# minGRU layer followed by a top-1 routed mixture of experts

A Trainium2 kernel in raw Bass, and a series of changes to it. Each change is traced through the code, then its result is given.

The kernel runs B = 8 sequences of S = 512 tokens through a gated recurrent scan, then layer normalization, top-1 expert routing, a two-layer expert network and a second normalization. Each engine has its own program in one block, and explicit semaphores order the engines and the DMAs. The tensor engine does the gate, routing and expert matmuls, ScalarE the sigmoids and part of the normalizations, and Vector the scans and routing arithmetic. Pool adds inputs for the first sequences, builds four of the one-hot `ohB` tiles and issues the gathers by index. Routing works on two groups of TG = 16 token tiles; the sync engine stores expert rows and, from the entries of `NORM_TILES`, the finished tiles of `y`.

## The inputs

The reference program's inputs, by name, type and shape:

~~~text
L0_attn_x: float32 [8, 512, 128]
L0_attn_Wz: float32 [128, 128]
L0_attn_bz: float32 [128]
L0_attn_Wh: float32 [128, 128]
L0_attn_bh: float32 [128]
L0_ffn_w_red: float32 [128, 16]
L0_ffn_wg: float32 [8, 16]
L0_ffn_W1: float32 [8, 128, 256]
L0_ffn_b1: float32 [8, 256]
L0_ffn_W2: float32 [8, 256, 128]
L0_ffn_b2: float32 [8, 128]
~~~

## The kernel

This version passes the check below. Parts that the changes do not touch are left out, as marked.

~~~python
import concourse.bass as bass
from concourse import mybir
from contextlib import ExitStack
B, S, C = 8, 512, 128
E, H, R = 8, 256, 16
P = 128
N = B * S
TB = S // P
G = 2
BG = B // G
TG = BG * TB
NG = TG * P
SG = (NG + E * (P - 1)) // P
MAIN = TG + E // 2
REST = SG - MAIN
QG = MAIN // 2
Q = G * QG
assert MAIN % 4 == 0
LN_EPS = 1e-5
NORM_MIN = 1e-4
CF_IDENT = 0
CF_DESC = CF_IDENT + P
CF_RESET = CF_DESC + TG * E
CF_TILE_E = CF_RESET + TG * E
CF_END = CF_TILE_E + SG * E
GW_WZ, GW_WH, GW_BZ, GW_BH, GW_END = 0, C, 2 * C, 2 * C + 1, 2 * C + 2
RW_RED, RW_WG, RW_END = 0, C, C + E
CB_BEFORE = 0
CB_ONES = CB_BEFORE + P
CB_END = CB_ONES + P
assert NG <= 2048
CH_SLOT = 0
CH_TILE = CH_SLOT + P
CH_TOKEN = CH_TILE + TG * SG
CH_END = CH_TOKEN + TG * SG
def build_mingru_top1_moe(nc, xT_d, gate_w_d, router_w_d, w1_d, b1_d, w2_d, b2_d, cf_d, cb_d, ch_d, out_d):
    f32, f16, bf16, i32, u32 = mybir.dt.float32, mybir.dt.float16, mybir.dt.bfloat16, mybir.dt.int32, mybir.dt.uint32
    ALU = mybir.AluOpType
    ACT = mybir.ActivationFunctionType
    AX = mybir.AxisListType
    x1_dram = [nc.dram_tensor(f"x1_rows_{g}", (NG, C), f32).ap() for g in range(G)]
    o_dram = [nc.dram_tensor(f"expert_out_rows_{g}", (SG * P, C), f32).ap() for g in range(G)]
    ctx = ExitStack()
    with ctx:
        def sb(name, shape, dt=f32):
            return ctx.enter_context(nc.sbuf_tensor(name, shape, dt))
        def sem(name):
            return ctx.enter_context(nc.semaphore(name))
# ... lines 49 to 130 left out
        bank = [ctx.enter_context(nc.psum_tensor(f"bank{i}", [P, 512], f32)) for i in range(8)]
# ... lines 132 to 134 left out
        RANK, COUNT, TABLE = 0, 128, 160
# ... lines 136 to 161 left out
        sgap_done, sig_done, score_done = sem("score_gap_done"), sem("score_sigmoids_done"), sem("score_done")
        sc = sem("score_chain")
        xg_done = [sem(f"x_gathered_{i}") for i in range(4)]
        xT_done, xgT_done, up_done, gelu_done = sem("x_transposed"), sem("xgT_copied"), sem("up_done"), sem("gelu_done")
        w1x_first, w1x_done, down_done, o_done = sem("w1_of_first_tiles_copied"), sem("w1_of_tiles_copied"), sem("down_done"), sem("o_copied")
        o_stored = [sem(f"o_stored_{g}") for g in range(G)]
        rest_zero, o_zeroed = sem("rest_zero"), [sem(f"o_rest_zeroed_{g}") for g in range(G)]
        r_x, r_xT, r_xgT, r_w1, r_up, r_gelu, r_down, r_o, r_stored = ([sem(f"rest_{n}_{g}") for g in range(G)] for n in (
            "x_gathered", "x_transposed", "xgT_copied", "w1_copied", "up_done", "gelu_done", "down_done", "o_copied", "o_stored"))
        og_done = [sem(f"o_gathered_{i}") for i in range(4)]
        res_done, st2_done, mv2_done, rstd2_done = sem("residual_done"), sem("stats2_done"), sem("mean_var2_done"), sem("rstd2_done")
        eps_ready, dev2_done = sem("eps_ready"), sem("deviations2_done")
        nmr2_done = sem("mean_rstd2_done")
        y_done, y_last, out_stored = sem("y_done"), sem("last_y_done"), sem("out_stored")
        LAG = 2
        VECTOR_ADDS = range(BG - 1, B)
        POOL_ADDS = range(BG - 1)
        added = lambda s: (s_late, VECTOR_ADDS.index(s) + 1) if s in VECTOR_ADDS else (s_done, POOL_ADDS.index(s) + 1)
        first_tile = lambda q: (q // QG) * SG + 2 * (q % QG)
        tok = lambda s: slice(s * S, (s + 1) * S)
        tiles = lambda s: slice(s * TB, (s + 1) * TB)
        landed = lambda q: 32 * (q // 4 + 1)
        POOL_TILES = lambda g: 4 if g == 0 else 0
        NORM_TILES = [(t, t + TB) for t in range(0, B * TB - TB, TB)]
        NORM_TILES += [(B * TB - TB, B * TB - TB // 2), (B * TB - TB // 2, B * TB)]
        table_base = lambda g: g * (TG - POOL_TILES(0))
        def used_tiles(engine, eng, g):
            eng.wait_ge(texp_done, g + 1)
            _, used = nc.values_load_multi_w_load_instructions(
                texp[0:1, g, SG:SG + 1], engines=[engine], min_val=0, max_val=SG,
                skip_runtime_bounds_check_because="VectorE's count is between TG and SG")
            return used[0]
        def rest_experts(engine, g):
            _, e = nc.values_load_multi_w_load_instructions(
                texp[0:1, g, MAIN:SG], engines=[engine], min_val=0, max_val=E - 1,
                skip_runtime_bounds_check_because="VectorE takes the minimum with E - 1 of a count that is never negative")
            return e
        block = ctx.enter_context(nc.Block())
        @block.sync
        def _(sp):
# ... lines 202 to 204 left out
            for s in range(1, B):
# ... lines 206 to 208 left out
                if s == 3:
                    sp.dma_start(cb[:, :], cb_d).then_inc(ld_cb, 16)
                    sp.dma_start(ch[:, :], ch_d).then_inc(ld_ch, 16)
            sp.dma_start(w1[:, :].rearrange("c (e h) -> c e h", e=E), w1_d.rearrange("e c h -> c e h")).then_inc(ld_w1, 16)
            sp.dma_start(w2[:, :, :, :], w2_d.rearrange("e (k p) c -> p e k c", p=P)).then_inc(ld_w2, 16)
# ... lines 214 to 229 left out
            def store_pair(q):
                g, a = q // QG, 2 * (q % QG)
                sp.wait_ge(o_done, q + 1)
                sp.dma_start(o_dram[g][a * P:(a + 2) * P, :].rearrange("(t p) c -> p t c", p=P),
                             osb[:, first_tile(q):first_tile(q) + 2, :]).then_inc(o_stored[g], 16)
            def store_rest(g):
                with sp.If(used_tiles(mybir.EngineType.SP, sp, g) > MAIN):
                    sp.wait_ge(o_zeroed[g], 16)
                    for i in range(REST):
                        sp.wait_ge(r_o[g], i + 1)
                        sp.dma_start(o_dram[g][(MAIN + i) * P:(MAIN + i + 1) * P, :], osb[:, g * SG + MAIN + i, :]).then_inc(r_stored[g], 16)
            def store_out(t, n):
                if t + n < B * TB:
                    sp.wait_ge(y_done, t + n)
                else:
                    sp.wait_ge(y_last, n)
                sp.dma_start(out_d[t * P:(t + n) * P, :].rearrange("(t p) c -> p t c", p=P), y[:, t:t + n, :]).then_inc(out_stored, 16)
            for q in range(Q):
                store_pair(q)
            for g in range(G):
                store_rest(g)
            for a, b in NORM_TILES:
                store_out(a, b - a)
            sp.wait_ge(out_stored, 16 * (B + 1))
        @block.tensor
        def _(pe):
            ident = cf[:, CF_IDENT:CF_IDENT + P]
            def gates(s):
                if s == 0:
                    pe.wait_ge(ld_gate, 16)
                pe.wait_ge(ld_x[s], 16)
                if s >= 2:
                    pe.wait_ge(z_done, s - 1)
                    pe.wait_ge(cand_done, s - 1)
                nc.tensor.matmul(pre_ps[s % 2][:, :], wh, xT[:, tok(s)], start=True, stop=True).then_inc(pre_done, 1)
                nc.tensor.matmul(k_ps[s % 2][:, :], wz, xT[:, tok(s)], start=True, stop=True).then_inc(k_done, 1)
            def router_weights():
                pe.wait_ge(rt_dve, 4)
                nc.tensor.matmul(route_ps[:, 0:E], ones16[:, :], wg_sq[:, :], start=True, stop=True)
                nc.tensor.matmul(route_ps[:, E:2 * E], wredc[:, :], wgT, start=True, stop=True).then_inc(rt_pe, 1)
            def to_tokens(s):
                if s >= 2:
                    pe.wait_ge(s_kept, s - 1)
                for j in range(TB):
                    last = nc.tensor.transpose(s_ps[s % 2][:, j * P:(j + 1) * P], sT[:, s % RING4, j * P:(j + 1) * P], ident)
                last.then_inc(stok_done, 1)
            def logits(s):
                if s == 0:
                    pe.wait_ge(router_ready, 1)
                if s % BG == 0 and s:
                    pe.wait_ge(gap_done, s // BG)
                for j in range(TB):
                    t = (s % BG) * TB + j
                    last = nc.tensor.matmul(logit_ps[:, t * E:(t + 1) * E], sT[:, s % RING4, j * P:(j + 1) * P],
                                            router[:, :], start=True, stop=True)
                last.then_inc(logit_done, 1)
            def tokens(s):
                pe.wait_ge(*added(s))
                if s == 0:
                    pe.wait_ge(ld_cf, 16)
                to_tokens(s)
                logits(s)
            def rank(g):
                pe.wait_ge(incl_done, g + 1)
                if g == 0:
                    pe.wait_ge(ld_cb, 16)
                if g:
                    pe.wait_ge(gidx_done, g)
                flat_oh = oh[:, :, :].rearrange("p e t -> p (e t)")
                flat_incl = incl[:, :, :].rearrange("p e t -> p (e t)")
                nc.tensor.matmul(route_ps[:, RANK:RANK + E * TG], cb[:, CB_BEFORE:CB_BEFORE + P], flat_oh, start=True, stop=False)
                nc.tensor.matmul(route_ps[:, RANK:RANK + E * TG], cb[:, CB_ONES:CB_ONES + P], flat_incl, start=False, stop=True)
                nc.tensor.matmul(route_ps[:, COUNT:COUNT + E], cb[:, CB_ONES:CB_ONES + P], incl[:, :, TG - 1],
                                 start=True, stop=True).then_inc(rank_done, 1)
            def table(g):
                pe.wait_ge(rhs_ready, g + 1)
                for t in range(TG):
                    if t < TG - POOL_TILES(g):
                        pe.wait_ge(table_ready, table_base(g) + t + 1)
                    elif t == TG - POOL_TILES(g):
                        pe.wait_ge(pool_lanes, POOL_TILES(g))
                    last = nc.tensor.matmul(route_ps[:, TABLE:TABLE + SG], ohB[:, t, :], rhsA[:, t, :],
                                            start=(t == 0), stop=(t == TG - 1))
                last.then_inc(table_done, 1)
            def x_transpose(q):
                if q < 2:
                    pe.wait_ge(z_done, B - 1 + q)
                pe.wait_ge(xg_done[q % 4], landed(q))
                if q >= 2:
                    pe.wait_ge(xgT_done, q - 1)
                for j in range(2):
                    last = nc.tensor.transpose(xT_ps[q % 2][:, j * P:(j + 1) * P], xg[:, first_tile(q) + j, :], ident)
                last.then_inc(xT_done, 1)
            def experts(q):
                g, a = q // QG, 2 * (q % QG)
                if q % QG == 0:
                    pe.wait_ge(texp_done, g + 1)
                _, e = nc.values_load_multi_w_load_instructions(
                    texp[0:1, g, a:a + 4], engines=[mybir.EngineType.PE], min_val=0, max_val=E - 1,
                    skip_runtime_bounds_check_because="VectorE takes the minimum with E - 1 of a count that is never negative")
                return {q: e[0:2], q + 1: e[2:4]}
            def up(q):
                pe.wait_ge(xgT_done, q + 1)
                if q < 2:
                    pe.wait_ge(w1x_first, q + 1)
                    pe.wait_ge(cand_done, B - 1 + q)
                else:
                    pe.wait_ge(w1x_done, q - 1)
                if q >= 2:
                    pe.wait_ge(gelu_done, q - 1)
                for j in range(2):
                    for k in range(H // P):
                        o = hT_ps[q % 2][:, (j * (H // P) + k) * P:(j * (H // P) + k + 1) * P]
                        last = nc.tensor.matmul(o, w1x[:, q % RING4, j, k * P:(k + 1) * P], xgT[:, q % 2, j * P:(j + 1) * P],
                                                start=True, stop=True)
                last.then_inc(up_done, 1)
            w2f = w2[:, :, :, :].rearrange("p e k c -> p (e k c)")
            def down(q, e):
                pe.wait_ge(gelu_done, q + 1)
                if q == 0:
                    pe.wait_ge(ld_w2, 16)
                if q < 2:
                    pe.wait_ge(s_kept, B - 1 + q)
                if q >= 2:
                    pe.wait_ge(o_done, q - 1)
                for j in range(2):
                    o = o_ps[q % 2][:, j * C:(j + 1) * C]
                    for k in range(H // P):
                        last = nc.tensor.matmul(o, hgT[:, q % 2, j, k, :], w2f[:, bass.ds(e[j] * H + k * C, C)],
                                                start=(k == 0), stop=(k == H // P - 1))
                last.then_inc(down_done, 1)
# ... lines 361 to 389 left out
                    tokens(s - LAG)
            tokens(B - 2)
            x_transpose(0)
            x_transpose(1)
            up(0)
            tokens(B - 1)
            rank(1)
            up(1)
            x_transpose(2)
            e_of = experts(0)
            down(0, e_of[0])
            x_transpose(3)
            up(2)
            down(1, e_of[1])
            x_transpose(4)
            up(3)
            e_of = experts(2)
            down(2, e_of[2])
            table(1)
            for q in range(3, Q):
                if q + 2 < Q:
                    x_transpose(q + 2)
                if q + 1 < Q:
                    up(q + 1)
                if q % 2 == 0:
                    e_of = experts(q)
                down(q, e_of[q])
            for g in range(G):
                rest(g)
        @block.scalar
        def _(act):
            def sigmoids(s):
                if s == 0:
                    act.wait_ge(gbias_ready, 2)
                if s >= 2:
                    act.wait_ge(h_done, s - 1)
                act.wait_ge(pre_done, s + 1)
                nc.scalar.activation(sg[:, s % 2, :], pre_ps[s % 2][:, :], ACT.Sigmoid, bias=bh).then_inc(sg_done, 1)
                act.wait_ge(k_done, s + 1)
                nc.scalar.activation(z[:, s % 2, :], k_ps[s % 2][:, :], ACT.Sigmoid, bias=bz)
                nc.scalar.activation(keep[:, s % 2, :], k_ps[s % 2][:, :], ACT.Sigmoid, bias=gate_bias[:, 0:1], scale=-1.0).then_inc(z_done, 1)
            def keep_tokens(s):
                act.wait_ge(stok_done, s + 1)
                nc.scalar.copy(x1[:, tiles(s), :].rearrange("p t c -> p (t c)"), s_ps[s % 2][:, :]).then_inc(s_kept, 1)
            def normalize(s):
                if s < BG:
                    act.wait_ge(rstd_done, s + 1)
                else:
                    act.wait_ge(nmr_late, (s - BG) // 2 + 1)
                for t in range(s * TB, TB // 2 if s == 0 else (s + 1) * TB):
                    last = nc.scalar.activation(x1[:, t, :], x1[:, t, :], ACT.Identity, bias=nmr[:, t:t + 1], scale=rstd[:, t:t + 1])
                last.then_inc(x1_done, 1)
            def score_sigmoids(g):
                act.wait_ge(sgap_done, g + 1)
                nc.scalar.activation(sp_[:, :, :], sgap[:, :, :], ACT.Sigmoid)
                nc.scalar.activation(sn_[:, :, :], sgap[:, :, :], ACT.Sigmoid, scale=-1.0).then_inc(sig_done, 1)
            def deviations(n):
                a, b = NORM_TILES[n]
                act.wait_ge(mv2_done, b)
                nc.scalar.activation(dev2[:, a:b], mv2[:, a:b, 1], ACT.Sqrt, bias=eps[:, 0:1]).then_inc(dev2_done, 1)
            def normalize2(n):
                act.wait_ge(nmr2_done, n + 1)
                for t in range(*NORM_TILES[n]):
                    nc.scalar.activation(y[:, t, :], og[:, t, :], ACT.Identity, bias=nmr2[:, t:t + 1],
                                         scale=rstd2[:, t:t + 1]).then_inc(y_done, 1)
            def copy_xT(q):
                act.wait_ge(xT_done, q + 1)
                if q >= 2:
                    act.wait_ge(up_done, q - 1)
                nc.scalar.copy(xgT[:, q % 2, 0:2 * P], xT_ps[q % 2][:, 0:2 * P]).then_inc(xgT_done, 1)
            def experts(q):
                g, a = q // QG, 2 * (q % QG)
                if q % QG == 0:
                    act.wait_ge(texp_done, g + 1)
                _, e = nc.values_load_multi_w_load_instructions(
                    texp[0:1, g, a:a + 4], engines=[mybir.EngineType.Activation], min_val=0, max_val=E - 1,
                    skip_runtime_bounds_check_because="VectorE takes the minimum with E - 1 of a count that is never negative")
                return {q: e[0:2], q + 1: e[2:4]}
            def copy_w1(q, e):
                act.wait_ge(ld_w1, 16)
                for j in range(2):
                    last = nc.scalar.copy(w1x[:, q % RING4, j, :], w1[:, bass.ds(e[j] * H, H)])
                last.then_inc(w1x_first, 1)
# ... lines 473 to 539 left out
        def _(pool):
            nc.gpsimd.memset(half[:, :], -0.5).then_inc(half_ready, 1)
            nc.gpsimd.memset(eps[:, :], LN_EPS).then_inc(eps_ready, 1)
            for g in range(G):
                nc.gpsimd.memset(osb[:, g * SG + MAIN:(g + 1) * SG, :], 0.0).then_inc(rest_zero, 1)
            pool.wait_ge(half_ready, 1)
            pool.wait_ge(norm_ready, 1)
            nc.gpsimd.tensor_tensor(inv_norm[:, :], norm_sq[:, :], half[:, 0:E], ALU.pow).then_inc(inv_norm_ready, 1)
            def add_input(s):
                pool.wait_ge(h_done, s + 1)
                if s >= RING4:
                    pool.wait_ge(logit_done, s - RING4 + 1)
                nc.gpsimd.tensor_tensor(sT[:, s % RING4, :], h[:, s % RING4, :], xT[:, tok(s)], ALU.add).then_inc(s_done, 1)
            def inverse_deviations(n, s, end):
                ts = slice(s * TB, end * TB)
                pool.wait_ge(mv_done, end)
                nc.gpsimd.tensor_scalar(var1[:, ts], mv[:, ts, 1], LN_EPS, None, ALU.add).then_inc(pool_ln, 1)
                nc.gpsimd.tensor_scalar(nmean[:, ts], mv[:, ts, 0], -1.0, None, ALU.mult)
                pool.wait_ge(pool_ln, 2 * n + 1)
                nc.gpsimd.tensor_tensor(rstd[:, ts], var1[:, ts], half[:, 0:(end - s) * TB], ALU.pow).then_inc(pool_ln, 1)
                pool.wait_ge(pool_ln, 2 * n + 2)
                nc.gpsimd.tensor_tensor(nmr[:, ts], nmean[:, ts], rstd[:, ts], ALU.mult).then_inc(rstd_done, end - s)
            def gather_tokens(q):
                g = q // QG
                if q % QG == 0:
                    pool.wait_ge(gidx_done, g + 1)
                    pool.wait_ge(x1_stored[g], 16 * BG)
                if q >= 4:
                    pool.wait_ge(xg_done[q % 4], landed(q - 4))
                for j in range(2):
                    a = 2 * (q % QG) + j
                    nc.gpsimd.indirect_dma_start(out=xg[:, first_tile(q) + j, :], out_offset=None, in_=x1_dram[g],
                                                 in_offset=bass.IndirectOffsetOnAxis(ap=gidx[:, g, a:a + 1], axis=0)
                                                 ).then_inc(xg_done[q % 4], 16)
            def gather_outputs(i):
                g, t = i // TG, i % TG
                if t == 0:
                    pool.wait_ge(o_zeroed[g], 16)
                    pool.wait_ge(o_stored[g], 16 * QG)
                    with pool.If(used[g] > MAIN):
                        pool.wait_ge(r_stored[g], 16 * REST)
                if i >= 4:
                    pool.wait_ge(og_done[i % 4], 16 * (i // 4))
                nc.gpsimd.indirect_dma_start(out=og[:, i, :], out_offset=None, in_=o_dram[g],
                                             in_offset=bass.IndirectOffsetOnAxis(ap=slot[:, g, t:t + 1], axis=0)).then_inc(og_done[i % 4], 16)
            def late_inverse(s):
                ts = slice(s * TB, (s + 2) * TB)
                pool.wait_ge(var_late, (s - BG) // 2 + 1)
                nc.gpsimd.tensor_tensor(rstd[:, ts], var1[:, ts], half[:, 0:2 * TB], ALU.pow).then_inc(rstd_late, 1)
            def table_lanes(g):
                pool.wait_ge(ld_ch, 16)
                pool.wait_ge(lane_ready, g + 1)
                for t in range(TG - POOL_TILES(g), TG):
                    nc.gpsimd.tensor_scalar(ohB[:, t, :], ch[:, CH_SLOT:CH_SLOT + P], lanef[:, t:t + 1], None,
                                            ALU.is_equal).then_inc(pool_lanes, 1)
            for s in range(BG - 1):
                add_input(s)
            inverse_deviations(0, 0, 2)
            inverse_deviations(1, 2, 3)
            inverse_deviations(2, 3, 4)
            table_lanes(0)
            for q in range(Q):
                gather_tokens(q)
                if q == 5:
                    late_inverse(BG)
                if q == 7:
                    late_inverse(BG + 2)
            used = [used_tiles(mybir.EngineType.Pool, pool, g) for g in range(G)]
            for g in range(G):
                with pool.If(used[g] > MAIN):
                    for a in range(MAIN, SG):
                        nc.gpsimd.indirect_dma_start(out=xg[:, g * SG + a, :], out_offset=None, in_=x1_dram[g],
                                                     in_offset=bass.IndirectOffsetOnAxis(ap=gidx[:, g, a:a + 1], axis=0)
                                                     ).then_inc(r_x[g], 16)
            for i in range(B * TB):
                gather_outputs(i)
        @block.vector
        def _(dve):
            dve.wait_ge(ld_gate, 16)
            nc.vector.tensor_scalar(gate_bias[:, 0:1], bz, -1.0, None, ALU.mult).then_inc(gbias_ready, 1)
            nc.vector.tensor_scalar(gate_bias[:, 1:2], bh, 0.5, None, ALU.add).then_inc(gbias_ready, 1)
            dve.wait_ge(gbias_ready, 2)
            def router_weights():
                nc.vector.memset(ones16[:, :], 1.0).then_inc(rt_dve, 1)
                dve.wait_ge(ld_rt, 16)
                nc.vector.reduce_sum(red_mean[:, 0:1], wredT, AX.X).then_inc(rt_dve, 1)
                dve.wait_ge(rt_dve, 2)
                nc.vector.tensor_scalar(red_mean[:, 1:2], red_mean[:, 0:1], 1.0 / C, None, ALU.mult).then_inc(rt_dve, 1)
                nc.vector.tensor_tensor(wg_sq[:, :], wgT, wgT, ALU.mult)
                dve.wait_ge(rt_dve, 3)
                nc.vector.tensor_scalar(wredc[:, :], wredT, red_mean[:, 1:2], None, ALU.subtract).then_inc(rt_dve, 1)
            def router_norms():
                dve.wait_ge(rt_pe, 1)
                nc.vector.tensor_scalar(norm_sq[:, :], route_ps[:, 0:E], NORM_MIN * NORM_MIN, None, ALU.max).then_inc(norm_ready, 1)
            def scale_router():
                dve.wait_ge(inv_norm_ready, 1)
                nc.vector.tensor_tensor(router[:, :], route_ps[:, E:2 * E], inv_norm[:, :], ALU.mult).then_inc(router_ready, 1)
            ROUTE, TILE_E = 4, 3
            def candidate(s):
                dve.wait_ge(sg_done, s + 1)
                nc.vector.scalar_tensor_tensor(out=cand[:, s % 2, :], in0=pre_ps[s % 2][:, :], scalar=gate_bias[:, 1:2],
                                               in1=sg[:, s % 2, :], op0=ALU.add, op1=ALU.max).then_inc(cand_done, 1)
            def gated(s):
                dve.wait_ge(z_done, s + 1)
                dve.wait_ge(cand_done, s + 1)
                nc.vector.tensor_tensor(zcand[:, s % 2, :], z[:, s % 2, :], cand[:, s % 2, :], ALU.mult).then_inc(zcand_done, 1)
            def scan(s):
                dve.wait_ge(zcand_done, s + 1)
                if s >= RING4:
                    dve.wait_ge(*added(s - RING4))
                nc.vector.tensor_tensor_scan(h[:, s % RING4, :], keep[:, s % 2, :], zcand[:, s % 2, :], 0.5,
                                             ALU.mult, ALU.add).then_inc(h_done, 1)
            def add_input(s):
                dve.wait_ge(h_done, s + 1)
                if s >= RING4:
                    dve.wait_ge(logit_done, s - RING4 + 1)
                nc.vector.tensor_tensor(sT[:, s % RING4, :], h[:, s % RING4, :], xT[:, tok(s)], ALU.add).then_inc(s_late, 1)
            def stat_tile(s, j):
                ins = nc.vector.bn_stats(st1[:, s % 2, j, :], x1[:, s * TB + j, :])
                if j == TB - 1:
                    ins.then_inc(st_done, 1)
            def stats(s):
                dve.wait_ge(s_kept, s + 1)
                for j in range(TB):
                    stat_tile(s, j)
            def mean_var(s):
                dve.wait_ge(st_done, s + 1)
                for j in range(TB):
                    last = nc.vector.bn_aggr(mv[:, s * TB + j, :], st1[:, s % 2, j, :])
                last.then_inc(mv_done, 1)
            def tile_cols(c, n, w):
                return cf[:, c:c + n * w].rearrange("p (t a) -> p t a", a=w)
            def over(ap, n):
                return ap.unsqueeze(2).to_broadcast([P, ap.shape[1], n])
            def route_experts(g):
                s = BG * (g + 1) - 1
                dve.wait_ge(logit_done, s + 1)
                L = logit_ps[:, 0:TG * E].rearrange("p (t e) -> p t e", e=E)
                nc.vector.reduce_max(mx[:, :], L, AX.X).then_inc(rc, 1)
                dve.wait_ge(s_kept, s + 1)
                stat_tile(s, 0)
                dve.wait_ge(rc, ROUTE * g + 1)
                nc.vector.tensor_tensor(gap[:, g, :, :], L, over(mx[:, :], E), ALU.subtract).then_inc(gap_done, 1)
                stat_tile(s, 1)
                dve.wait_ge(gap_done, g + 1)
                nc.vector.scalar_tensor_tensor(out=key[:, :, :], in0=gap[:, g, :, :], scalar=0.0,
                                               in1=tile_cols(CF_DESC, TG, E), op0=ALU.is_equal, op1=ALU.mult).then_inc(rc, 1)
                stat_tile(s, 2)
                dve.wait_ge(rc, ROUTE * g + 2)
                nc.vector.reduce_max(kmx[:, :], key[:, :, :], AX.X).then_inc(rc, 1)
                stat_tile(s, 3)
                dve.wait_ge(rc, ROUTE * g + 3)
                nc.vector.tensor_tensor(oh[:, :, :].rearrange("p e t -> p t e"), key[:, :, :], over(kmx[:, :], E),
                                        ALU.is_equal).then_inc(rc, 1)
                mean_var(s)
                dve.wait_ge(rc, ROUTE * g + 4)
                nc.vector.tensor_tensor_scan(incl[:, :, :].rearrange("p e t -> p (e t)"), cf[:, CF_RESET:CF_RESET + E * TG],
                                             oh[:, :, :].rearrange("p e t -> p (e t)"), 0.0, ALU.mult, ALU.add).then_inc(incl_done, 1)
            def score_gap(g):
                if g == 0:
                    dve.wait_ge(rstd_done, BG)
                else:
                    dve.wait_ge(rstd_late, 2)
                nc.vector.tensor_tensor(sgap[:, :, :], gap[:, g, :, :], over(rstd[:, g * TG:(g + 1) * TG], E), ALU.mult).then_inc(sgap_done, 1)
            def by_expert(ap):
                return ap.rearrange("p e t -> p t e")
            def lanes(ts):
                for t in ts:
                    nc.vector.tensor_scalar(ohB[:, t, :], ch[:, CH_SLOT:CH_SLOT + P], lanef[:, t:t + 1], None,
                                            ALU.is_equal).then_inc(table_ready, 1)
            RK, BS = 3, 9
            def route_slots(g):
                dve.wait_ge(rank_done, g + 1)
                nc.vector.tensor_tensor(rsel[:, :, :], route_ps[:, RANK:RANK + E * TG].rearrange("p (e t) -> p e t", t=TG),
                                        oh[:, :, :], ALU.mult).then_inc(rk, 1)
                nc.vector.tensor_scalar(cnt[:, 0, :], route_ps[:, COUNT:COUNT + E], float(P - 1), None, ALU.add).then_inc(bs, 1)
                dve.wait_ge(rk, RK * g + 1)
                with nc.allow_low_precision(reason="ranks are whole numbers below 2**24"):
                    nc.vector.reduce_sum(tok_rank[:, :], by_expert(rsel[:, :, :]), AX.X).then_inc(rk, 1)
                dve.wait_ge(bs, BS * g + 1)
                nc.vector.tensor_scalar(cnt[:, 1, :], cnt[:, 0, :], 7, None, ALU.logical_shift_right).then_inc(bs, 1)
                dve.wait_ge(rk, RK * g + 2)
                nc.vector.tensor_scalar(lane[:, :], tok_rank[:, :], P - 1, None, ALU.bitwise_and).then_inc(rk, 1)
                dve.wait_ge(bs, BS * g + 2)
                nc.vector.tensor_tensor_scan(ends[:, :], cb[:, CB_ONES:CB_ONES + E], cnt[:, 1, :], 0.0, ALU.mult, ALU.add).then_inc(bs, 1)
                dve.wait_ge(rk, RK * g + 3)
                nc.vector.tensor_copy(lanef[:, :], lane[:, :]).then_inc(lane_ready, 1)
                dve.wait_ge(bs, BS * g + 3)
                nc.vector.tensor_tensor(base[:, :], ends[:, :], cnt[:, 1, :], ALU.subtract).then_inc(bs, 1)
                nc.vector.tensor_scalar(rtile[:, :], tok_rank[:, :], 7, None, ALU.logical_shift_right).then_inc(bs, 1)
                dve.wait_ge(bs, BS * g + 5)
                nc.vector.tensor_tensor(bsel[:, :, :], over(base[:, :], TG), oh[:, :, :], ALU.mult).then_inc(bs, 1)
                dve.wait_ge(lane_ready, g + 1)
                lanes(range(0, 1))
                dve.wait_ge(bs, BS * g + 6)
                nc.vector.reduce_sum(tok_base[:, :], by_expert(bsel[:, :, :]), AX.X).then_inc(bs, 1)
                lanes(range(1, 2))
                dve.wait_ge(bs, BS * g + 7)
                nc.vector.tensor_tensor(tile_of[:, :], tok_base[:, :], rtile[:, :], ALU.add).then_inc(bs, 1)
                lanes(range(2, 3))
                dve.wait_ge(bs, BS * g + 8)
                nc.vector.tensor_tensor(ohA[:, :, :], ch[:, CH_TILE:CH_TILE + TG * SG].rearrange("p (t a) -> p t a", a=SG),
                                        over(tile_of[:, :], SG), ALU.is_equal).then_inc(bs, 1)
                lanes(range(3, 4))
                dve.wait_ge(bs, BS * g + 9)
                nc.vector.tensor_tensor(rhsA[:, :, :], ohA[:, :, :], ch[:, CH_TOKEN:CH_TOKEN + TG * SG].rearrange("p (t a) -> p t a", a=SG),
                                        ALU.mult).then_inc(rhs_ready, 1)
            def output_slots(g):
                nc.vector.scalar_tensor_tensor(out=slot[:, g, :], in0=tok_base[:, :], scalar=float(P), in1=tok_rank[:, :],
                                               op0=ALU.mult, op1=ALU.add).then_inc(slot_done, 1)
            def tile_experts(g):
                nc.vector.tensor_tensor(tcmp[:, :, :], tile_cols(CF_TILE_E, SG, E),
                                        ends[:, :].unsqueeze(1).to_broadcast([P, SG, E]), ALU.is_ge).then_inc(te, 1)
                dve.wait_ge(te, TILE_E * g + 1)
                nc.vector.reduce_sum(tsum[:, :], tcmp[:, :, :], AX.X).then_inc(te, 1)
                dve.wait_ge(te, TILE_E * g + 2)
                nc.vector.tensor_scalar(tsum[:, :], tsum[:, :], float(E - 1), None, ALU.min).then_inc(te, 1)
                dve.wait_ge(te, TILE_E * g + 3)
                nc.vector.tensor_copy(texp[:, g, SG:SG + 1], ends[:, E - 1:E])
                nc.vector.tensor_copy(texp[:, g, 0:SG], tsum[:, :]).then_inc(texp_done, 1)
            def gather_index(g):
                dve.wait_ge(table_done, g + 1)
                nc.vector.tensor_copy(gidx[:, g, :], route_ps[:, TABLE:TABLE + SG]).then_inc(gidx_done, 1)
            def scores(g):
                dve.wait_ge(sig_done, g + 1)
                nc.vector.reciprocal(rn_[:, :, :], sn_[:, :, :]).then_inc(sc, 1)
                dve.wait_ge(sc, 3 * g + 1)
                nc.vector.tensor_tensor(rn_[:, :, :], rn_[:, :, :], sp_[:, :, :], ALU.mult).then_inc(sc, 1)
                dve.wait_ge(sc, 3 * g + 2)
                nc.vector.reduce_sum(den[:, :], rn_[:, :, :], AX.X).then_inc(sc, 1)
                dve.wait_ge(sc, 3 * g + 3)
                nc.vector.reciprocal(score[:, g, :], den[:, :]).then_inc(score_done, 1)
            def experts(q):
                g, a = q // QG, 2 * (q % QG)
                if q % QG == 0:
                    dve.wait_ge(texp_done, g + 1)
                _, e = nc.values_load_multi_w_load_instructions(
                    texp[0:1, g, a:a + 4], engines=[mybir.EngineType.DVE], min_val=0, max_val=E - 1,
                    skip_runtime_bounds_check_because="VectorE takes the minimum with E - 1 of a count that is never negative")
                return {q: e[0:2], q + 1: e[2:4]}
            def copy_w1(q, e):
                if q >= RING4:
                    dve.wait_ge(up_done, q - RING4 + 1)
                for j in range(2):
                    last = nc.vector.tensor_copy(w1x[:, q % RING4, j, :], w1[:, bass.ds(e[j] * H, H)])
                last.then_inc(w1x_done, 1)
            def add_b2(q, e):
                dve.wait_ge(down_done, q + 1)
                if q == 0:
                    dve.wait_ge(ld_b2, 16)
                for j in range(2):
                    last = nc.vector.tensor_tensor(osb[:, first_tile(q) + j, :], o_ps[q % 2][:, j * C:(j + 1) * C],
                                                   b2[:, bass.ds(e[j] * C, C)], ALU.add)
                last.then_inc(o_done, 1)
            def rest(g):
                with dve.If(used_tiles(mybir.EngineType.DVE, dve, g) > MAIN):
                    e = rest_experts(mybir.EngineType.DVE, g)
                    dve.wait_ge(up_done, Q)
                    dve.wait_ge(o_zeroed[g], 16)
                    for i in range(REST):
                        nc.vector.tensor_copy(w1x[:, 0, 0, :], w1[:, bass.ds(e[i] * H, H)]).then_inc(r_w1[g], 1)
                        dve.wait_ge(r_down[g], i + 1)
                        nc.vector.tensor_tensor(osb[:, g * SG + MAIN + i, :], o_ps[0][:, 0:C],
                                                b2[:, bass.ds(e[i] * C, C)], ALU.add).then_inc(r_o[g], 1)
            def combine(i):
                if i < B * TB:
# ... lines 806 to 810 left out
                    nc.vector.scalar_tensor_tensor(out=og[:, i, :], in0=og[:, i, :], scalar=score[:, i // TG, i % TG:i % TG + 1],
                                                   in1=x1[:, i, :], op0=ALU.mult, op1=ALU.add).then_inc(res_done, 1)
                if 1 <= i <= B * TB:
                    dve.wait_ge(res_done, i)
# ... lines 815 to 818 left out
            def inverse2(n):
                a, b = NORM_TILES[n]
                dve.wait_ge(dev2_done, n + 1)
                nc.vector.reciprocal(rstd2[:, a:b], dev2[:, a:b]).then_inc(rstd2_done, 1)
                dve.wait_ge(rstd2_done, n + 1)
                if n < len(NORM_TILES) - 1:
                    nc.vector.scalar_tensor_tensor(out=nmr2[:, a:b], in0=mv2[:, a:b, 0], scalar=-1.0, in1=rstd2[:, a:b],
                                                   op0=ALU.mult, op1=ALU.mult).then_inc(nmr2_done, 1)
                else:
                    for t in range(a, b):
                        nc.vector.tensor_scalar(y[:, t, :], og[:, t, :], mv2[:, t, 0:1], rstd2[:, t:t + 1],
                                                ALU.subtract, ALU.mult).then_inc(y_last, 1)
            def late_variances(s):
                ts = slice(s * TB, (s + 2) * TB)
                dve.wait_ge(mv_done, s + 2)
                nc.vector.tensor_scalar(var1[:, ts], mv[:, ts, 1], LN_EPS, None, ALU.add).then_inc(var_late, 1)
            def late_mean_rstd(s):
                ts = slice(s * TB, (s + 2) * TB)
                dve.wait_ge(rstd_late, (s - BG) // 2 + 1)
                nc.vector.scalar_tensor_tensor(out=nmr[:, ts], in0=mv[:, ts, 0], scalar=-1.0, in1=rstd[:, ts],
                                               op0=ALU.mult, op1=ALU.mult).then_inc(nmr_late, 1)
            def normalize(t0, t1):
                for t in range(t0, t1):
                    last = nc.vector.tensor_scalar(x1[:, t, :], x1[:, t, :], mv[:, t, 0:1], rstd[:, t:t + 1], ALU.subtract, ALU.mult)
                last.then_inc(x1_dve, 1)
            router_weights()
            for s in range(B):
# ... lines 846 to 854 left out
                    normalize(TB // 2, TB)
                    route_slots(0)
                    lanes(range(4, TG - POOL_TILES(0)))
                    gather_index(0)
                    tile_experts(0)
                    output_slots(0)
                    score_gap(0)
                    gated(s)
                else:
                    gated(s)
                    if s >= LAG and s != BG + 1:
                        mean_var(s - LAG)
                    if s == B - 1:
                        late_variances(BG)
                scan(s)
                if s in VECTOR_ADDS:
                    add_input(s)
                if s == 0:
                    scale_router()
            stats(B - 2)
            mean_var(B - 2)
            late_mean_rstd(BG)
            route_experts(1)
            late_variances(BG + 2)
            e_in = experts(2)
            copy_w1(2, e_in[2])
            route_slots(1)
            late_mean_rstd(BG + 2)
            e_of = experts(0)
            add_b2(0, e_of[0])
            copy_w1(3, e_in[3])
            dve.wait_ge(rstd_late, 2)
            normalize((B - 1) * TB, B * TB)
            lanes(range(4, TG - 6))
# ... lines 889 to 917 left out
def kernel(L0_attn_x, L0_attn_Wz, L0_attn_bz, L0_attn_Wh, L0_attn_bh, L0_ffn_w_red, L0_ffn_wg, L0_ffn_W1, L0_ffn_b1,
# ... lines 919 to 926 left out
    cf[:, CF_DESC:CF_RESET] = np.tile(np.arange(E, 0, -1), TG)
    cf[:, CF_RESET:CF_TILE_E] = np.tile(np.arange(TG) > 0, E)
# ... lines 929 to 934 left out
    ch[:, CH_TILE:CH_TOKEN] = np.tile(np.arange(SG), TG)
# ... lines 936 to 950 left out
    args = [nc.dram_tensor(f"{n}_dram", a.shape, mb.dt.from_np(a.dtype), kind="ExternalInput").ap() for n, a in arrays.items()]
    out = nc.dram_tensor("out_dram", (N, C), mb.dt.float32, kind="ExternalOutput").ap()
# ... lines 953 to 956 left out
~~~

## The check

Each version is built for the chip and then run in the instruction-level simulator with its race detector on. The run must end, and the outputs must be finite and agree with the reference within bounds. A version can fail by a data race (a PSUM bank conflict among them), a semaphore race, a deadlock, NaN or inf, wrong values, a read of memory that it has not written, or a refusal by the build. The simulator fills memory that was never written with NaN and refuses most reads of bytes that still belong to an earlier tile.

## Change 1, to the kernel above

~~~diff
--- before.py
+++ after.py
@@ -174,9 +174,6 @@
         nmr2_done = sem("mean_rstd2_done")
         y_done, y_last, out_stored = sem("y_done"), sem("last_y_done"), sem("out_stored")
         LAG = 2
-        VECTOR_ADDS = range(BG - 1, B)
-        POOL_ADDS = range(BG - 1)
-        added = lambda s: (s_late, VECTOR_ADDS.index(s) + 1) if s in VECTOR_ADDS else (s_done, POOL_ADDS.index(s) + 1)
         first_tile = lambda q: (q // QG) * SG + 2 * (q % QG)
         tok = lambda s: slice(s * S, (s + 1) * S)
         tiles = lambda s: slice(s * TB, (s + 1) * TB)
@@ -284,7 +281,10 @@
                                             router[:, :], start=True, stop=True)
                 last.then_inc(logit_done, 1)
             def tokens(s):
-                pe.wait_ge(*added(s))
+                if s < BG - 1:
+                    pe.wait_ge(s_done, s + 1)
+                else:
+                    pe.wait_ge(s_late, s - BG + 2)
                 if s == 0:
                     pe.wait_ge(ld_cf, 16)
                 to_tokens(s)
@@ -645,8 +645,10 @@
                 nc.vector.tensor_tensor(zcand[:, s % 2, :], z[:, s % 2, :], cand[:, s % 2, :], ALU.mult).then_inc(zcand_done, 1)
             def scan(s):
                 dve.wait_ge(zcand_done, s + 1)
-                if s >= RING4:
-                    dve.wait_ge(*added(s - RING4))
+                if RING4 <= s < RING4 + BG - 1:
+                    dve.wait_ge(s_done, s - RING4 + 1)
+                elif s >= RING4:
+                    dve.wait_ge(s_late, s - RING4 - BG + 2)
                 nc.vector.tensor_tensor_scan(h[:, s % RING4, :], keep[:, s % 2, :], zcand[:, s % 2, :], 0.5,
                                              ALU.mult, ALU.add).then_inc(h_done, 1)
             def add_input(s):
@@ -867,7 +869,7 @@
                     if s == B - 1:
                         late_variances(BG)
                 scan(s)
-                if s in VECTOR_ADDS:
+                if s >= BG - 1:
                     add_input(s)
                 if s == 0:
                     scale_router()
~~~

The change deletes `VECTOR_ADDS`, `POOL_ADDS` and `added`, and writes their conditions and counts directly into `tokens`, `scan` and Vector's loop over `s`. Two things are to be checked: whether each count awaited on `s_done` or `s_late` is the ordinal of the `add_input` that writes or reads the ring slot concerned, and whether no remaining line of the kernel reads a deleted name.

`tokens(s)` reads `sT[:, s % RING4, ...]`. Pool runs `add_input` for `range(BG - 1)`, that is s = 0, 1, 2, with one `s_done` each, so sequence s is increment s + 1. Vector runs it for s = 3 to 7 with one `s_late` each, so sequence s is increment s − 2; with BG = 4, `s - BG + 2` is that number, 1 for s = 3 and 5 for s = 7.

`scan(s)` overwrites `h[:, s % RING4, :]`, which `add_input(r)` read for r = s − RING4. The test `RING4 <= s < RING4 + BG - 1` selects r = 0, 1, 2 and awaits `s_done` at r + 1. The `elif` takes r ≥ 3 and awaits `s_late` at r − 2. Each count is the ordinal of the right add.

In the printed code `added` was read in `tokens` and `scan`, both rewritten. `VECTOR_ADDS` was read in `added` and the loop test, now `s >= BG - 1`, true for 3 to 7. `POOL_ADDS` was read in `added`; Pool's loop writes `range(BG - 1)` itself. Every wait keeps its semaphore and count.

Verdict: it passes the check.

Result: the version passed the check.

## Change 2, to the kernel above

~~~diff
--- before.py
+++ after.py
@@ -248,7 +248,9 @@
                 store_pair(q)
             for g in range(G):
                 store_rest(g)
-            for a, b in NORM_TILES:
+            for t in range(0, TG, TB):
+                store_out(t, TB)
+            for a, b in NORM_TILES[1:]:
                 store_out(a, b - a)
             sp.wait_ge(out_stored, 16 * (B + 1))
         @block.tensor
~~~

The change makes the sync engine store the first `TG` tiles in blocks of `TB` through a loop of their own, followed by the entries of `NORM_TILES[1:]`. Two things are to be checked: whether the two loops together store each tile of `y` to `out_d` exactly once, and whether `16 * (B + 1)` on `out_stored` is the total that all issued stores add.

`range(0, TG, TB)` is 0, 4, 8, 12, so the new loop issues four stores that cover tiles 0 to 15. `NORM_TILES` still has nine entries: (0, 4) through (24, 28) in steps of four, then (28, 30) and (30, 32). Its tail `NORM_TILES[1:]` starts at (4, 8), so tiles 4 to 15 are stored a second time. The second `store_out(4, 4)` awaits `y_done` at 8, exactly as the first did, and nothing between them waits on `out_stored`. The DMA page of the Trainium skill says that data descriptors carry no barrier and that a later one may finish writing first. Two unordered writes to the same rows of `out_d` are a data race, met at tiles 4 to 7. Both copy the same `y` tiles, so the two writes carry the same values.

On `out_stored`, 4 + 8 = 12 stores add 192, while the wait is for 16 · 9 = 144. That is a second fault, since the wait can pass with stores still in flight. It stands after all stores, so the unordered write is met first.

Verdict: it fails with a data race.

Result: the version failed with a data race.

~~~text
RaceCondition: Single-core race (core 0)
WRITE(out_dram) without proper synchronization with prior op WRITE(out_dram) that updates out_stored to 32, but this WRITE only waited on out_stored >= 0. Both are SDMA packets (numbered per (queue, engine) ring, over the whole run, in the order their producers registered them): prior is packets on HWDGE queue of SP (qSPDynamicHW) engines 0,1,2,3,4,5,6,7,8,9,10,11,12,13,14,15 (#48 on engine 0); current is packets on HWDGE queue of SP (qSPDynamicHW) engines 0,1,2,3,4,5,6,7,8,9,10,11,12,13,14,15 (#51 on engine 0): same ring (engine 0), but no packet from #48 up to (not including) #51 carries DMB [cut]
[cut]
~~~

## Change 3, to the kernel above

~~~diff
--- before.py
+++ after.py
@@ -586,18 +586,13 @@
                 ts = slice(s * TB, (s + 2) * TB)
                 pool.wait_ge(var_late, (s - BG) // 2 + 1)
                 nc.gpsimd.tensor_tensor(rstd[:, ts], var1[:, ts], half[:, 0:2 * TB], ALU.pow).then_inc(rstd_late, 1)
-            def table_lanes(g):
-                pool.wait_ge(ld_ch, 16)
-                pool.wait_ge(lane_ready, g + 1)
-                for t in range(TG - POOL_TILES(g), TG):
-                    nc.gpsimd.tensor_scalar(ohB[:, t, :], ch[:, CH_SLOT:CH_SLOT + P], lanef[:, t:t + 1], None,
-                                            ALU.is_equal).then_inc(pool_lanes, 1)
+                pool.wait_ge(rstd_late, (s - BG) // 2 + 1)
+                nc.gpsimd.tensor_tensor(nmr[:, ts], nmean[:, ts], rstd[:, ts], ALU.mult).then_inc(nmr_late, 1)
             for s in range(BG - 1):
                 add_input(s)
             inverse_deviations(0, 0, 2)
             inverse_deviations(1, 2, 3)
             inverse_deviations(2, 3, 4)
-            table_lanes(0)
             for q in range(Q):
                 gather_tokens(q)
                 if q == 5:
@@ -634,7 +629,7 @@
             def scale_router():
                 dve.wait_ge(inv_norm_ready, 1)
                 nc.vector.tensor_tensor(router[:, :], route_ps[:, E:2 * E], inv_norm[:, :], ALU.mult).then_inc(router_ready, 1)
-            ROUTE, TILE_E = 4, 3
+            ROUTE, TILE_E, RK, BS = 4, 3, 3, 9
             def candidate(s):
                 dve.wait_ge(sg_done, s + 1)
                 nc.vector.scalar_tensor_tensor(out=cand[:, s % 2, :], in0=pre_ps[s % 2][:, :], scalar=gate_bias[:, 1:2],
~~~

The change removes `table_lanes` from Pool, makes `late_inverse` also compute `nmr` and increment `nmr_late`, and defines `RK` and `BS` beside `ROUTE`. Two things are to be checked: whether `table(0)` still gets its `pool_lanes` count and written `ohB` tiles, and whether the `nmean` columns that `late_inverse` reads are written and its `nmr` writes are ordered with those of `late_mean_rstd`.

`POOL_TILES` still gives 4 for group 0. `table(0)` awaits `table_ready` for t = 0 to 11, then at t = 12 executes `pe.wait_ge(pool_lanes, POOL_TILES(g))` for a count of 4. Vector's `lanes` calls for group 0 write `ohB` tiles 0 to 11. Tiles 12 to 15 and the four `pool_lanes` increments came from `table_lanes(0)`, which is deleted, so `pool_lanes` stays at 0.

The tensor engine stops there, and `table_done` stays 0. Vector stops in `gather_index(0)`, which awaits 1, so `gidx_done` stays 0 and `score_gap(0)` behind it never issues. Pool stops in `gather_tokens(0)`, which awaits `gidx_done` at 1; ScalarE's `score_sigmoids(0)` lacks `sgap_done`. No engine can move another.

`late_inverse` holds a second fault. It reads `nmean` columns 16 to 31, while the three `inverse_deviations` calls write columns 0 to 15. It also writes the `nmr` columns of `late_mean_rstd`; both wait on `rstd_late`, neither waits on the other, and both raise `nmr_late`. Those calls follow `gather_tokens(5)` and `gather_tokens(7)`, so Pool is stopped before them.

Verdict: it deadlocks.

Result: the version deadlocked.

~~~text
DeadlockException: Deadlock detected!
simulate(): machine quiescent with 23 timeline(s) still parked — deadlock:
  core 0 I-1512: parked on SemWait { wait: SyncWait { sync_type: semaphore, id: 163, ant_name: Some("score_gap_done"), wait_mode: sem_ge_imm, wait_value: Some(1), wait_reg: None }, receive_overhead_ns: 8 }
  core 0 I-1513: parked on DeviceAcquire { device: Engine { engine: Activation, component: WAIT_STAGE }, role: OTHER, parts: DeviceParts { mask: 65535, mode: 0 } }
  core 0 I-1515: parked on DeviceAcquire { device: Engine { engine: Activation, component: WAIT_STAGE }, role: OTHER, parts: DeviceParts { mask: 65535, mode: 0 } }
  core 0 I-2558: parked on SemWait { wait: SyncWait { sync_type: semaphore, id: 160, ant_name: Some("gather_index_done"), wait_mode: sem_ge_imm, wait_value: Some(1), wait_reg: None }, receive_overhead_ns: 8 }
[cut]
~~~
